# A change to a kernel

A Trainium2 kernel in raw Bass. Each change is traced through the code before it is run; then its result is given, and at the end why.

## The inputs

From the reference program:

~~~python
kernel_name = 'mk_prb_d4_jaxref_r8_e42a52'
~~~

The reference program's inputs, by name, type and shape:

~~~text
L0_attn_x: float32 [4, 512, 256]
L0_attn_A: float32 [256, 64]
L0_attn_B: float32 [256, 64]
L0_attn_C_w: float32 [256, 256]
L0_attn_C_b: float32 [256]
L0_attn_D_w: float32 [256, 256]
L0_attn_D_b: float32 [256]
L0_attn_log_delta: float32 [256]
L0_ffn_in_gamma: float32 [256]
L0_ffn_in_beta: float32 [256]
L0_ffn_agg_w: float32 [256, 256]
L0_ffn_agg_b: float32 [256]
L0_ffn_pn_gamma: float32 [256]
L0_ffn_pn_beta: float32 [256]
L0_ffn_d1_w: float32 [256, 1024]
L0_ffn_d1_b: float32 [1024]
L0_ffn_d2_w: float32 [1024, 256]
L0_ffn_d2_b: float32 [256]
L0_ffn_bc_w: float32 [256, 256]
L0_ffn_bc_b: float32 [256]
L0_ffn_gate_w: float32 [256, 256]
L0_ffn_gate_b: float32 [256]
L0_ffn_out_gamma: float32 [256]
L0_ffn_out_beta: float32 [256]
L1_ffn_gate_w: float32 [32, 256]
L1_ffn_gate_b: float32 [32]
L1_ffn_w_gate: float32 [32, 256, 128]
L1_ffn_b_gate: float32 [32, 128]
L1_ffn_w_up: float32 [32, 256, 128]
L1_ffn_b_up: float32 [32, 128]
L1_ffn_w_down: float32 [32, 128, 256]
L1_ffn_b_down: float32 [32, 256]
L2_attn_Wq: float32 [256, 1024]
L2_attn_Wk: float32 [256, 1024]
L2_attn_Wv: float32 [256, 2048]
L2_attn_Wg: float32 [256, 2048]
L2_attn_Ws: float32 [256, 1024]
L2_attn_Wo: float32 [2048, 256]
L2_attn_g_norm_weight: float32 [128]
L2_ffn_ln1_w: float32 [256]
L2_ffn_ln2_w: float32 [256]
L2_ffn_kv_d_w: float32 [256, 64]
L2_ffn_q_d_w: float32 [256, 64]
L2_ffn_k_u_w: float32 [64, 128]
L2_ffn_v_u_w: float32 [64, 256]
L2_ffn_q_u_w: float32 [64, 128]
L2_ffn_rope_k_w: float32 [256, 128]
L2_ffn_rope_q_w: float32 [64, 128]
L2_ffn_o_w: float32 [256, 256]
L2_ffn_sh_gate: float32 [256, 128]
L2_ffn_sh_up: float32 [256, 128]
L2_ffn_sh_down: float32 [128, 256]
L2_ffn_r_gate: float32 [7, 256, 128]
L2_ffn_r_up: float32 [7, 256, 128]
L2_ffn_r_down: float32 [7, 128, 256]
L2_ffn_router_w: float32 [256, 7]
L2_ffn_router_b: float32 [7]
L3_attn_qkv: float32 [256, 768]
L3_attn_o_proj: float32 [256, 256]
L3_attn_gamma: float32 [256]
L3_attn_beta: float32 [256]
L3_ffn_gate_w: float32 [256, 8]
L3_ffn_w0: float32 [8, 256, 512]
L3_ffn_w1: float32 [8, 256, 512]
L3_ffn_wo: float32 [8, 512, 256]
L3_ffn_decoder_segment_ids: int32 [4, 256]
L3_ffn_decoder_positions: int32 [4, 256]
~~~

## The kernel

This version passes the check below. Parts that the changes do not touch are left out, as marked.

~~~python
from contextlib import ExitStack
import numpy as np
import concourse.bass as bass
from concourse import mybir
F32 = mybir.dt.float32
ALU = mybir.AluOpType
ACT = mybir.ActivationFunctionType
AX = mybir.AxisListType
P = 128
ROW = 260
B, T, D = 4, 512, 256
TOK = B * T
TILES = TOK // P
DC = D // P
GROUPS = TILES // 2
TB = T // P
NEG = -1e30
C_ID, C_TRI, C_NEG, C_BLK, C_EVEN, C_HALF, C_ONE, C_COUNT = 0, 128, 256, 384, 512, 514, 530, 531
# ... lines 19 to 28 left out
    def __init__(self, eng, sem, base=0, total=None):
        self.eng, self.sem, self.base, self.total, self.n = eng, sem, base, total, 0
# ... lines 31 to 36 left out
def wait_apart(eng, sem, value, waited):
    eng.wait_ge(sem, value)
    eng.sem_inc(waited, 1)
class Stage:
    def __init__(self, nc, keep, scope, name):
        self.nc, self.keep, self.scope, self.name = nc, keep, scope, name
    def sem(self, name):
        handle = self.nc.alloc_semaphore(name=f"{self.name}_{name}")
        self.keep.append(handle)
        return handle
    def sb(self, name, shape):
        return self.scope.enter_context(self.nc.sbuf_tensor(f"{self.name}_{name}", shape, F32))
# ... lines 49 to 52 left out
    def ps(self, name, shape):
        return self.scope.enter_context(self.nc.psum_tensor(f"{self.name}_{name}", shape, F32))
# ... lines 55 to 59 left out
def split_matmul(pe, out, left, right, start, stop, **kw):
    for k, (a, b) in enumerate(((left.hi, right.hi), (left.hi, right.lo), (left.lo, right.hi))):
        ins = pe.matmul(out, a, b, start=start and k == 0, stop=stop and k == 2, **kw)
# ... lines 63 to 73 left out
def on_all_partitions(row, n):
    return row.unsqueeze(0).to_broadcast([n] + list(row.shape))
# ... lines 76 to 80 left out
    sem = st.sem
# ... lines 82 to 124 left out
class Normalise:
    BANKS = 4
    BY_DVE = 0
    def __init__(self, st, core, src, tok_out, out_T, eps, rms=False, gain=None, shift=None, also_load=None, ring=4,
                 turned=None, parts=2, row=None, banks=None):
        self.core, self.src, self.tok_out, self.out_T, self.eps, self.rms = core, src, tok_out, out_T, eps, rms
# ... lines 131 to 135 left out
            own_row = st.sb("row", [P, ring, D])
            row = [own_row[:, k, :] for k in range(ring)]
        self.row = row
# ... lines 139 to 156 left out
    def sync(self, sp):
        for k, w in enumerate((self.gain, self.shift)):
# ... lines 159 to 162 left out
    def part_stats(self, dve, part):
        raw, tiles = self.raw, slice(part * self.PER, (part + 1) * self.PER)
# ... lines 165 to 206 left out
    def part_power(self, pool, part):
        tiles = slice(part * self.PER, (part + 1) * self.PER)
# ... lines 209 to 214 left out
    def tile_turn(self, pe, t):
        pe.wait_ge(self.rows_ready, t + 1)
        before, by_act = t - len(self.banks), TILES - self.BY_DVE
# ... lines 218 to 221 left out
        for c in range(DC):
            ins = pe.transpose(self.bank(t)[:, c * P:(c + 1) * P], self.row_of(t)[:, c * P:(c + 1) * P], self.core.ident)
# ... lines 224 to 234 left out
    def tile_out(self, act, t):
        act.wait_ge(self.rows_turned, t + 1)
        out, turned = col_group(self.out_T, t // 2, t % 2), self.bank(t)[:, 0:D]
        if not self.n_gain:
            act.activation(out, turned.rearrange("p (c q) -> p c q", c=DC), ACT.Copy).then_inc(self.rows_taken, 1)
            return
        for c in range(DC):
# ... lines 242 to 244 left out
            else:
                ins = act.activation(out[:, c, :], turned[:, c * P:(c + 1) * P], ACT.Copy, scale=self.gs[:, 0, c:c + 1])
# ... lines 247 to 265 left out
class NormaliseSplit(Normalise):
    BEHIND, AT = 3, 8
    def __init__(self, st, core, src, tok_out, dst, eps, w):
        Normalise.__init__(self, st, core, src, tok_out, None, eps, also_load=w.load_first)
# ... lines 270 to 286 left out
    def scalar(self, act):
        w = self.w
        for t in range(TILES):
            if t == self.AT:
                act.wait_ge(w.arrived[0], 96)
                act.activation(w.parts.hi[:, 0, :], w.raw[:, 0, :], ACT.Copy).then_inc(w.hi_ready, B)
            act.wait_ge(self.rows_turned, t + 1)
            act.activation(col_group(self.dst.hi, t // 2, t % 2),
                           self.bank(t)[:, 0:D].rearrange("p (c q) -> p c q", c=DC), ACT.Copy).then_inc(self.hi_out, 1)
# ... lines 296 to 306 left out
class MixWeights:
# ... lines 308 to 317 left out
    def load(self, sp):
# ... lines 319 to 321 left out
        for k, n in enumerate(("L0_attn_C_b", "L0_attn_D_b", "L0_ffn_gate_b", "L0_ffn_bc_b", "L0_attn_log_delta")):
            sp.dma_start(self.cols[:, k, :], in_chunks(dram[n]), allow_slow_non_contiguous=True
                         ).then_inc(self.small_in, 16)
        for k, n in enumerate(("in_gamma", "in_beta", "agg_b", "pn_gamma", "pn_beta", "d2_b")):
# ... lines 326 to 331 left out
        for k, n in enumerate("AB"):
# ... lines 333 to 337 left out
        for k, n in enumerate(("L0_ffn_out_gamma", "L0_ffn_out_beta")):
            sp.dma_start(self.out_norm[:, k, :], on_all_partitions(dram[n], P)).then_inc(self.out_in, 16)
def layer0_mix(nc, st, core, w, gsT, gateT, last_rows, also_store):
    sem = st.sem
# ... lines 342 to 364 left out
    with nc.Block() as block:
# ... lines 366 to 370 left out
        def _(pe):
# ... lines 372 to 391 left out
            def turn_rows(n, src):
                for c in range(DC):
                    ins = pe.transpose(turned[:, B * c:B * c + B], src[:, c * P:(c + 1) * P], core.ident[0:B, 0:B])
                ins.then_inc(s["t_turned"], 1)
            def strip(j):
                return slice(32 * j, 32 * j + 32)
# ... lines 398 to 412 left out
            for b in range(KS):
# ... lines 414 to 419 left out
                for c in range(DC):
                    for j in range(4):
                        ins = pe.matmul(p_up[strip(j), :], tT[:, c, :], w.up[:, c, 2 * j * P:2 * (j + 1) * P],
                                        start=(c == 0), stop=(c == DC - 1), skip_group_check=True)
# ... lines 424 to 428 left out
                for n in range(2):
                    ins = pe.transpose(hidden_turned[:, n * P:(n + 1) * P], hidden[:, n * P:(n + 1) * P], core.ident)
# ... lines 431 to 435 left out
                for k in range(2):
                    for j in range(4):
                        ins = pe.matmul(p_down[strip(j), :], hT[:, k, strip(j)], w.down[:, 2 * j + k, :],
                                        start=(k == 0), stop=(k == 1), skip_group_check=True)
# ... lines 440 to 458 left out
        def _(act):
# ... lines 460 to 479 left out
            for b in range(KS):
# ... lines 481 to 487 left out
                act.activation(partial[:], p_down, ACT.Copy).then_inc(s["partial_copied"], 1)
# ... lines 489 to 492 left out
        def _(pool):
            for n in range(KS + 1):
# ... lines 495 to 502 left out
                for g in range(k * GROUPS // SHIFTS, (k + 1) * GROUPS // SHIFTS):
                    x = core.x[:, 2 * g:2 * g + 2, :]
                    pool.tensor_tensor(x, x, w.out_norm[:, 1, :].unsqueeze(1).to_broadcast([P, 2, D]), ALU.add
                                       ).then_inc(s["x_shifted"], 1)
        @block.vector
        def _(dve):
# ... lines 509 to 550 left out
            choose(dve.tensor_tensor(pick[:], core.ident[:, 0:B], core.ident[:, 32:32 + B], ALU.add))
            choose(dve.tensor_tensor(pick[:], pick[:], core.ident[:, 64:64 + B], ALU.add))
            choose(dve.tensor_tensor(pick[:], pick[:], core.ident[:, 96:96 + B], ALU.add))
# ... lines 554 to 572 left out
            dve.tensor_tensor(core.bcT[:], to_all.rearrange("p (c b) -> p c b", b=B),
                              cols[:, 3, :].unsqueeze(2).to_broadcast([P, DC, B]), ALU.add).then_inc(s["bc_done"], 1)
def layer0_join(nc, st, core, w, gsT, gateT):
    sem = st.sem
    y, gain = core.xn, w.out_norm[:, 0, :]
    SLOTS, HALF = 4, TILES // 2
    diag = st.sb("diag", [P, DC + DC * B, P])
    row = st.sb("row", [P, SLOTS, D])
    raw = st.sb("raw", [P, TILES, 6])
    mean, var, rstd = (st.sb(n, [P, TILES]) for n in ("mean", "var", "rstd"))
    sums, ff = st.ps("sums", [P, SLOTS, 512]), st.ps("ff", [P, SLOTS, 512])
    names = "diag_ready sums_back ff_back rows_copied x_added y_ready stats dve_step var_ready rstd_ready gained added".split()
    s = {n: sem(n) for n in names}
    with nc.Block() as block:
        @block.scalar
        def _(act):
            for c in range(DC):
                act.activation(diag[:, c, :], core.ident, ACT.Copy, scale=core.ab_sum[:, c:c + 1]
                               ).then_inc(s["diag_ready"], 1)
            for b in range(B):
                for c in range(DC):
                    act.activation(diag[:, DC * (b + 1) + c, :], core.ident, ACT.Copy, scale=core.bcT[:, c, b:b + 1]
                                   ).then_inc(s["diag_ready"], 1)
            for t in range(TILES):
# ... lines 597 to 599 left out
                act.activation(row[:, t % SLOTS, :], sums[:, t % SLOTS, 0:D], ACT.Copy).then_inc(s["rows_copied"], 1)
        @block.tensor
        def _(pe):
            for t in range(TILES):
# ... lines 604 to 608 left out
                for out, src, first, ready in ((sums, gsT, 0, s["sums_back"]), (ff, gateT, DC * (b + 1), s["ff_back"])):
# ... lines 610 to 614 left out
        def _(pool):
            for half in range(2):
                tiles = slice(half * HALF, (half + 1) * HALF)
# ... lines 618 to 625 left out
        def _(dve):
            do = Steps(dve, s["dve_step"])
            for half in range(2):
                tiles = slice(half * HALF, (half + 1) * HALF)
# ... lines 630 to 638 left out
                me, mo, m, x = raw[:, tiles, 1], raw[:, tiles, 4], mean[:, tiles], var[:, tiles]
                do(dve.tensor_tensor(x, me, mo, ALU.subtract))
                do(dve.tensor_tensor(x, x, x, ALU.mult))
                do(dve.scalar_tensor_tensor(out=x, in0=raw[:, tiles, 2], scalar=4.0 / D, in1=x, op0=ALU.mult,
                                            op1=ALU.add))
                do(dve.scalar_tensor_tensor(out=x, in0=raw[:, tiles, 5], scalar=4.0 / D, in1=x, op0=ALU.mult,
                                            op1=ALU.add))
                dve.tensor_scalar(x, x, 0.25, 1e-6, ALU.mult, ALU.add).then_inc(s["var_ready"], 1)
                do(dve.tensor_tensor(m, me, mo, ALU.add))
                do(dve.tensor_scalar(m, m, 0.5, None, ALU.mult))
            def add(t):
                dve.wait_ge(s["gained"], t + 1)
                dve.wait_ge(s["rstd_ready"], t // HALF + 1)
                dve.wait_ge(s["x_added"], t + 1)
                dve.scalar_tensor_tensor(out=core.x[:, t, :], in0=y[:, t, :], scalar=rstd[:, t:t + 1],
                                         in1=core.x[:, t, :], op0=ALU.mult, op1=ALU.add).then_inc(s["added"], 1)
            for t in range(TILES):
                dve.scalar_tensor_tensor(out=y[:, t, :], in0=y[:, t, :], scalar=mean[:, t:t + 1], in1=gain,
                                         op0=ALU.subtract, op1=ALU.mult).then_inc(s["gained"], 1)
                if t:
                    add(t - 1)
            add(TILES - 1)
class Attention1:
    HD, H2, PAD = 16, 8, 32
    def __init__(self, st, core, slots, bank4):
        HD, H2, PAD = self.HD, self.H2, self.PAD
        self.core, self.slots = core, slots
        self.keys, self.e = st.sb("keys", [P, 2, DC, P]), st.sb("e", [P, 2, H2, P])
        self.vals, self.sums = st.sb("vals", [P, 2, H2, PAD]), st.sb("sums", [P, 2, DC, P])
# ... lines 668 to 676 stand in the diff
    def sync(self, sp):
        self.slots.load_rest(sp)
    def gpsimd(self, pool):
        pool.memset(self.vals[:], 1.0).then_inc(self.ones, 1)
# ... lines 681 to 687 stand in the diff
            pe.wait_ge(self.keys_ready, 2 * g + p + 1)
            if not first:
                pe.wait_ge(self.exp_ready, 2 * g + p)
            for c, j in heads:
                rows = self.keys[32 * j:32 * j + 32, p, c, :]
# ... lines 693 to 705 stand in the diff
            pe.wait_ge(self.tile_done, 2 * g + p + 1)
            for c in range(DC):
                ins = pe.transpose(self.po[:, p, 1, c, :], self.sums[:, p, c, :], self.core.ident)
            ins.then_inc(self.out_ready, 1)
        pe.sem_inc(self.summed, 2)
        pe.sem_inc(self.out_ready, 2)
        scores(0, 0, first=True)
        scores(0, 1)
        values(0, 0)
        for g in range(GROUPS - 1):
            scores(g + 1, 0)
            values(g, 1)
            back(g, 0)
            scores(g + 1, 1)
            values(g + 1, 0)
            back(g, 1)
        values(GROUPS - 1, 1)
        back(GROUPS - 1, 0)
        back(GROUPS - 1, 1)
    def scalar(self, act):
        core, HD = self.core, self.HD
        def key_rows(g, p):
            act.activation(self.keys[:, p, :, :], col_group(core.xnT, g, p), ACT.Copy,
                           scale=core.consts[:, C_EVEN + p:C_EVEN + p + 1]).then_inc(self.keys_ready, 1)
        def value_rows(g, p):
            act.wait_ge(self.summed, 2 * g + p + 1)
            act.activation(self.vals[:, p, :, 0:HD],
                           self.own(core.xn[:, bass.ds(2 * g + p, 1), :].rearrange("q t d -> q (t d)"), p),
                           ACT.Copy).then_inc(self.vals_ready, 1)
        def weights(g, p):
            act.wait_ge(self.scores_ready, 2 * g + p + 1)
            act.activation(self.e[:, p, :, :].rearrange("q (c j) k -> q j c k", c=DC), self.ps[:, :, p, :, :], ACT.Exp,
                           scale=HD ** -0.5).then_inc(self.exp_ready, 1)
        def copy_sums(g, p):
            act.wait_ge(self.summed, 2 * g + p + 3)
            act.wait_ge(self.out_ready, 2 * g + p + 1)
            act.activation(self.sums[:, p], self.po[:, p, 0], ACT.Copy).then_inc(self.sums_copied, 1)
        act.sem_inc(self.sums_copied, 2)
        key_rows(0, 0)
        key_rows(0, 1)
        act.wait_ge(self.ones, 1)
        value_rows(0, 0)
        weights(0, 0)
        value_rows(0, 1)
        for g in range(GROUPS - 1):
            key_rows(g + 1, 0)
            weights(g, 1)
            copy_sums(g, 0)
            value_rows(g + 1, 0)
            key_rows(g + 1, 1)
            weights(g + 1, 0)
            copy_sums(g, 1)
            value_rows(g + 1, 1)
        weights(GROUPS - 1, 1)
        copy_sums(GROUPS - 1, 0)
# ... lines 761 to 770 stand in the diff
            o = self.po[:, p, 1].rearrange("q c (j d) -> q (c j) d", d=self.PAD)
            dve.reciprocal(self.inv[:, p, :], o[:, :, HD]).then_inc(self.inv_ready, 1)
            dve.wait_ge(self.inv_ready, n + 1)
            dve.tensor_tensor(self.part[:, p, :, :], o[:, :, 0:HD],
                              self.inv[:, p, :].unsqueeze(2).to_broadcast([P, H2, HD]), ALU.mult
                              ).then_inc(self.scaled, 1)
            dve.wait_ge(self.scaled, n + 1)
            x = self.own(core.x[:, bass.ds(n, 1), :].rearrange("q t d -> q (t d)"), p)
# ... lines 779 to 790 stand in the diff
class AbcWeights:
    WQ, WV = 3 * DC * P, 3 * DC * P + 2 * DC * 2 * P
    WC = WV + 2 * D
    def __init__(self, st, dram, raw):
        self.dram, self.PV = dram, 2 * P
        self.raw, self.parts = raw, st.sb_parts("w", [P, 2, self.WC])
        self.arrived, self.hi_ready, self.split = [st.sem("w0_in"), st.sem("w1_in")], st.sem("w_hi"), st.sem("w_split")
    def qks(self, t, slot):
        return t[:, slot, 0:self.WQ].rearrange("p (k c n) -> p k c n", k=3, c=DC)
    def vg(self, t, slot):
        return t[:, slot, self.WQ:self.WV].rearrange("p (k c n) -> p k c n", k=2, c=DC)
    def out(self, t, slot):
        return t[:, slot, self.WV:self.WC].rearrange("p (h n) -> p h n", h=2)
    def load(self, sp, slot, hp):
        for k, n in enumerate(("Ws", "Wq", "Wk")):
            sp.dma_start(self.qks(self.raw, slot)[:, k, :, :],
                         in_chunks(self.dram["L2_attn_" + n])[:, :, bass.ds(hp * P, P)]
                         ).then_inc(self.arrived[slot], 16)
        for k, n in enumerate(("Wv", "Wg")):
            sp.dma_start(self.vg(self.raw, slot)[:, k, :, :],
                         in_chunks(self.dram["L2_attn_" + n])[:, :, bass.ds(hp * self.PV, self.PV)]
                         ).then_inc(self.arrived[slot], 16)
        sp.dma_start(self.out(self.raw, slot), in_chunks(self.dram["L2_attn_Wo"])[:, bass.ds(hp * 2, 2), :]
                     ).then_inc(self.arrived[slot], 16)
    def load_first(self, sp):
        for slot in range(2):
            self.load(sp, slot, slot)
def layer2_abc(nc, st, core, dram, a, w, aT, w2):
    sem = st.sem
# ... lines 820 to 823 left out
    ones = core.consts[:, C_ONE:C_ONE + 1].to_broadcast([P, T])
# ... lines 825 to 837 left out
    on = st.sb("on", [P, 2, NCH, DV])
# ... lines 839 to 845 left out
    names = ("once_in q_ready k_ready s_ready v_ready g_ready q_copied k_copied s_clipped e_ready "
             "c_ready r_ready v_copied tanh_ready gate_ready k_turned e_turned k_tok_ready e_tok_ready "
             "scores_ready sm_ready hk_sums hk_step ok_ready lgT_ready lg_turned hv_sums hv_step logit_step ex_ready "
# ... lines 849 to 852 left out
    row = [x[:, 0, c, :] for x in (v, gate) for c in range(NCH)]
# ... lines 854 to 857 left out
    BEFORE = {"s": ("gate_ready", 2, 0, 0), "k": ("k_tok_ready", 1, 0, 0), "q": ("hv_step", 3, 0, 0),
# ... lines 859 to 878 left out
    with nc.Block() as block:
        @block.sync
        def _(sp):
            sp.dma_start(gnorm[:], dram["L2_attn_g_norm_weight"].unsqueeze(1),
# ... lines 883 to 891 left out
        def _(pool):
# ... lines 893 to 896 left out
            def unit(u, k, first, last):
# ... lines 898 to 908 left out
                pool.tensor_tensor(gated_by(k), gated_by(k),
                                   rstd[:].rearrange("t (h c) -> t c h", h=2).unsqueeze(3).to_broadcast(
# ... lines 911 to 914 left out
        def _(pe):
            def ring_free(name, u):
                by, per, step, own = BEFORE[name]
                if own or u:
# ... lines 919 to 942 left out
            def turn(fill, src, need, done, u):
                ring_free(fill, u)
                pe.wait_ge(s[need], per_unit.get(need, 1) * (u + 1))
                for t in range(NCH):
                    ins = pe.transpose(bank(fill)[:, t * P:(t + 1) * P], src[:, t * P:(t + 1) * P], core.ident)
                ins.then_inc(s[done], 1)
            def scores(u, k):
# ... lines 950 to 953 left out
                for c in range(NCH):
                    for h in range(2):
                        rows, cols = slice(DK * h, DK * h + DK), slice(c * P, (c + 1) * P)
                        ins = pe.matmul(pst[:, h, c, :], kT[rows, k % 2, cols], qT[rows, k % 2, cols],
                                        start=True, stop=True)
                ins.then_inc(s["scores_ready"], 1)
            def chunk_sums(u, k):
# ... lines 961 to 964 left out
                for c in range(3):
                    for h in range(2):
                        m = slice(DK * h, DK * h + DK)
# ... lines 968 to 977 left out
            def turn_out(u):
                pe.wait_ge(s["on_ready"], u + 1)
                for h in range(2):
                    for c in range(NCH):
                        ins = pe.transpose(pde[:, h, c * P:(c + 1) * P], on[:, h, c, :], core.ident)
# ... lines 983 to 994 left out
            def ok(u, k):
                pe.wait_ge(s["sm_ready"], 2 * (u + 1))
                pe.wait_ge(s["hk_step"], 3 * (u + 1))
                for c in range(1, NCH):
                    for h in range(2):
                        m = slice(DK * h, DK * h + DK)
                        pe.matmul(pc[m, c * P:(c + 1) * P], hk[m, c - 1, :], qT[m, k % 2, c * P:(c + 1) * P],
                                  start=(c == 1), stop=False, skip_group_check=True)
                for c in range(NCH):
                    for h in range(2):
                        m = slice(DK * h, DK * h + DK)
                        ins = pe.matmul(pc[m, c * P:(c + 1) * P], e_tok[:, k % 2, c, m], sm[:, h, c, :], start=False,
                                        stop=(c == NCH - 1), skip_group_check=True)
                ins.then_inc(s["ok_ready"], 1)
            def turn_logits(u):
                pe.wait_ge(s["lgT_ready"], u + 1)
                for t in range(NCH):
                    ins = pe.transpose(pc[:, t * P:(t + 1) * P], lgT[:, t * P:(t + 1) * P], core.ident)
                ins.then_inc(s["lg_turned"], 1)
            def turn_w(u):
                pe.wait_ge(s["wt_ready"], u + 1)
                for t in range(NCH):
                    ins = pe.transpose(pc[:, t * P:(t + 1) * P], wt[:, t, :], core.ident)
                ins.then_inc(s["w_turned"], 1)
            def weights(u, k):
# ... lines 1020 to 1022 left out
                for c in range(NCH):
                    for h in range(2):
                        rows, cols = slice(DK * h, DK * h + DK), slice(c * P, (c + 1) * P)
# ... lines 1026 to 1028 left out
                for c in range(1, NCH):
                    for h in range(2):
                        rows = slice(DK * h, DK * h + DK)
                        pe.matmul(pov[:, h, c, :], wT[rows, c * P:(c + 1) * P], hv[rows, c - 1, :],
                                  start=(c == 1), stop=False, skip_group_check=True)
            def ov(u, k):
                for h in range(2):
                    pe.wait_ge(s["am_ready"], 2 * u + h + 1)
                    for c in range(NCH):
                        ins = pe.matmul(pov[:, h, c, :], am[:, h, c, :], v[:, k % 2, c, DV * h:DV * h + DV],
                                        start=False, stop=(c == NCH - 1), skip_group_check=True)
# ... lines 1040 to 1082 left out
        def _(act):
            act.preload_act_table(ACT.Exp)
            act.wait_ge(s["once_in"], 16)
            def split_weights(slot, loads):
                act.wait_ge(w_in[slot], loads)
                act.activation(w_in_parts.hi[:, slot, :], w_raw[:, slot, :], ACT.Copy).then_inc(w_hi, B)
            def copy(ready, n, out, in_, done, **kw):
                act.wait_ge(s[ready], n)
                act.activation(out, in_, ACT.Copy, **kw).then_inc(s[done], 1)
# ... lines 1092 to 1107 left out
            def emit(u):
                act.wait_ge(s["o_turned"], u + 1)
                act.activation(oT.hi[:], pde[:], ACT.Copy, scale=gnorm[:, 0:1]).then_inc(s["oT_ready"], 1)
# ... lines 1111 to 1150 left out
        def _(dve):
            tri8 = core.tri.unsqueeze(1).to_broadcast([P, NCH, P])
# ... lines 1153 to 1159 left out
            def project_c(u, k):
                dve.wait_ge(s["e_ready"], u + 1)
                dve.tensor_tensor_scan(rT[:, k % 2], ones, eT[:, k % 2], 0.0, ALU.mult, ALU.add
                                       ).then_inc(s["c_ready"], 1)
            def project_r(u, k, half):
                cols = slice(half * (T // 2), (half + 1) * (T // 2))
                dve.wait_ge(s["c_ready"], u + 1)
                dve.reciprocal(rT[:, k % 2, cols], rT[:, k % 2, cols]).then_inc(s["r_ready"], 1)
            def project_g(u, k, half):
                c = slice(2 * half, 2 * half + 2)
# ... lines 1170 to 1173 left out
            def mask(ready, dst, done, u):
                dve.wait_ge(s[ready], u + 1)
                for h in range(2):
                    dve.tensor_tensor(dst[:, h], pst[:, h], tri8, ALU.mult).then_inc(s[done], 1)
# ... lines 1178 to 1215 left out
            def unit(u, k, first, last):
                n, kn = u + 1, (k + 1) % PER
                mask("scores_ready", sm, "sm_ready", u)
# ... lines 1219 to 1239 left out
                do(dve.tensor_tensor(heads8(lg[:]), heads8(chunks(pc[:])), mx[:].unsqueeze(2).to_broadcast([P, 8, DK]),
# ... lines 1241 to 1247 left out
                dve.tensor_tensor(heads8(wt[:]), heads8(ex[:]), den[:].unsqueeze(2).to_broadcast([P, 8, DK]),
# ... lines 1249 to 1256 left out
                mask("am_sums", am, "am_ready", u)
# ... lines 1258 to 1278 left out
        at = 0
# ... lines 1280 to 1298 left out
def layer2_attention(nc, st, core, dram, aT, w, also_load):
    sem = st.sem
    H, LAT, HD = 16, 64, 16
# ... lines 1302 to 1309 left out
    mask = st.scope.enter_context(nc.sbuf_tensor(st.name + "_mask", [P, 5, P], r32))
# ... lines 1311 to 1319 left out
    names = ("zeros mask_ready low_ready rot_ready v_ready low_copied rot_taken rot_done spread v_copied "
             "sums_ready max_turned s_ready t_ready reduced peak peaks_ready shifted exp_ready masked sums_copied "
             "o_back inv_ready o_ready o_turned oT_ready y_ready y_added pool_waited").split()
# ... lines 1323 to 1339 left out
    for g in range(G + 2):
        for pair in range(2):
            behind = g - 2 if pair == 0 else g - 1
            for k_s, k_t in BESIDE:
                if g < G:
                    place(("s", g, pair, k_s), "reduced")
                if 0 <= behind < G:
                    place(("t", behind, 1 - pair, k_t), "exp_ready")
                if pair == 0 and k_s == BESIDE[0][0] and 1 <= g <= G:
                    place(("peaks", g - 1), "shifted")
        if g >= 2:
            place(("sums", g - 2), "sums_copied")
    for b in range(B + 2):
        if b < B:
            for half in range(2):
                place(("back", b, half), "o_ready")
# ... lines 1356 to 1371 left out
    def strip(j):
        return slice(32 * j, 32 * j + 32)
    with nc.Block() as block:
        @block.tensor
        def _(pe):
# ... lines 1377 to 1381 left out
            def project(b):
# ... lines 1383 to 1388 left out
                for o_ in range(DC):
                    cols = slice(o_ * P, (o_ + 1) * P)
# ... lines 1391 to 1407 left out
            def scores(ps, g, k, n, i):
                (b, c, p), (q, k0, k1, at) = of(g), S_PIECES[k[1]][n]
                j = 2 * k[0] + i
                return pe.matmul(ps[:, i, at:at + k1 - k0], qm[strip(j), p, c, b * T + q * P:b * T + (q + 1) * P],
                                 keys[strip(j), p, c, b * T + k0:b * T + k1], start=(n == 0), stop=(k[1] > 0),
                                 skip_group_check=True)
            def turned(ps, g, k, n, i):
                (b, c, p), (kb, at) = of(g), T_PIECES[k[1]][n]
                j = 2 * k[0] + i
                return pe.matmul(ps[:, i, at:at + T - kb * P], keys[strip(j), p, c, b * T + kb * P:b * T + (kb + 1) * P],
                                 qm[strip(j), p, c, b * T + kb * P:(b + 1) * T], start=(n == 0), stop=True,
                                 skip_group_check=True)
            def fill(g, pair, k_s, k_t):
# ... lines 1421 to 1431 left out
                if with_s and k_s[1] == 0:
                    for i in range(2):
                        last_s = pe.matmul(ps[:, i, :], mask[:, 0, :], mask[:, 1:5, :], start=False, stop=True,
                                           skip_group_check=True)
# ... lines 1436 to 1439 left out
            def values(g):
                b, c, p = of(g)
                po = free(("sums", g))[:, 0, :]
                for kb, done in ((0, 5), (1, 6), (3, 6), (2, 6)):
                    pe.wait_ge(s["masked"], 6 * g + done)
                    for j in range(4):
                        at = (8 * c + 2 * j + p) * VW
                        ins = pe.matmul(po[strip(j), kb * P:T], v[:, b, kb, at:at + 32],
                                        probs[:, g % 2, j, K_AT[kb]:K_AT[kb] + T - kb * P],
                                        start=(kb == 0), stop=(kb == 2), skip_group_check=True)
                ins.then_inc(s["sums_ready"], 1)
            def peaks(g):
                ps = free(("peaks", g))[:, 0, :]
                pe.wait_ge(s["peaks_ready"], g + 1)
                for q in range(TB):
                    ins = pe.transpose(ps[:, q * P:(q + 1) * P], nm[:, g % 2, q, :], core.ident)
                ins.then_inc(s["max_turned"], 1)
            def back(b):
                pe.wait_ge(s["sums_copied"], 4 * (b + 1))
                for half in range(2):
                    ps = free(("back", b, half))
                    for t in range(2):
                        at = b * T + (2 * half + t) * P
                        for k in range(4):
                            ins = pe.transpose(ps[:, t, k * P:(k + 1) * P], qm[:, k % 2, k // 2, at:at + P], core.ident)
                    ins.then_inc(s["o_back"], 1)
            def turn_o(b):
                pe.wait_ge(s["o_ready"], 2 * (b + 1))
                ps = free(("oT", b))
                for t in range(TB):
                    for c in range(DC):
                        ins = pe.transpose(ps[:, c, t * P:(t + 1) * P], o[:, b % 2, t, c * P:(c + 1) * P], core.ident)
# ... lines 1472 to 1483 left out
            for g in range(G + 2):
# ... lines 1485 to 1487 left out
                for pair in range(2):
                    for n, (k_s, k_t) in enumerate(BESIDE):
# ... lines 1490 to 1510 left out
        def _(pool):
# ... lines 1512 to 1525 left out
            for g in range(G):
                for n, (pair, k) in enumerate(T_ORDER):
                    pool.wait_ge(s["exp_ready"], 6 * g + n + 1)
# ... lines 1529 to 1531 left out
                    ins.then_inc(s["masked"], 1)
# ... lines 1533 to 1538 left out
        def _(act):
            act.preload_act_table(ACT.Exp)
            act.activation(mask[:, 0, :], core.ident, ACT.Copy).then_inc(s["mask_ready"], 1)
# ... lines 1542 to 1544 left out
            for b in range(B):
                act.wait_ge(s["low_ready"], b + 1)
                act.activation(low[:, b % 2, :], slot["low", b][:, 0, :], ACT.Copy).then_inc(s["low_copied"], 1)
# ... lines 1548 to 1551 left out
            def copy_sums(g):
                b, c, p = of(g)
                act.wait_ge(s["sums_ready"], g + 1)
                act.activation(qm[:, p, c, b * T:(b + 1) * T], slot["sums", g][:, 0, :], ACT.Copy
                               ).then_inc(s["sums_copied"], 1)
            act.wait_ge(s["spread"], 8 * B)
            for g in range(G):
                for n, (pair, k) in enumerate(T_ORDER):
                    act.wait_ge(s["t_ready"], 6 * g + n + 1)
                    w = 2 * P if k == 2 else T
                    act.activation(probs[:, g % 2, 2 * pair:2 * pair + 2, T_AT[k]:T_AT[k] + w],
                                   slot["t", g, pair, k][:, :, 0:w], ACT.Exp).then_inc(s["exp_ready"], 1)
# ... lines 1564 to 1566 left out
            for b in range(B):
                act.wait_ge(s["o_turned"], b + 1)
                act.activation(oT[:, b % 2], slot["oT", b], ACT.Copy).then_inc(s["oT_ready"], 1)
# ... lines 1570 to 1573 left out
        def _(dve):
# ... lines 1575 to 1619 left out
            def normalise_heads(b):
                for half in range(2):
# ... lines 1622 to 1624 left out
                    dve.reciprocal(inv[:, n % 2], ps[:, :, :, HD]).then_inc(s["inv_ready"], 1)
                    dve.wait_ge(s["inv_ready"], n + 1)
# ... lines 1627 to 1685 left out
def experts(nc, st, core, spec, aT, router, also_load):
    sem = st.sem
    E = spec.experts
    I = spec.gate.shape[2]
# ... lines 1690 to 1730 left out
    def first_hi(act):
        act.wait_ge(w_in[0], 48)
        for p in range(PIECES):
            cols = slice(p * PIECE, (p + 1) * PIECE)
            act.activation(w.hi[:, 0, cols], w_raw[:, 0, cols], ACT.Copy).then_inc(w_hi, 1)
# ... lines 1736 to 1746 left out
    py = st.ps("py", [P, 2, 4, D])
# ... lines 1748 to 1769 left out
    def choose(dve):
# ... lines 1771 to 1779 left out
        dve.sem_inc(y_taken, 1)
# ... lines 1781 to 1815 left out
    with nc.Block() as block:
# ... lines 1817 to 1827 left out
        def _(pe):
            pe.sem_inc(y_ready, RING)
            pe.wait_ge(router.loaded, 32)
            pe.wait_ge(router.padded, 1)
            for h in range(2):
                for c in range(DC):
                    for j in range(4):
                        g = 4 * h + j
                        ins = pe.matmul(turned[h][32 * j:32 * j + 32, :], router.w[:, c, :],
                                        aT[:, c, g * 2 * P:(g + 1) * 2 * P], start=(c == 0), stop=(c == DC - 1),
                                        skip_group_check=True)
# ... lines 1839 to 1881 left out
        def _(act):
            for tb in range(BLOCKS):
                if tb == BY_DVE:
                    for h in range(2):
                        act.wait_ge(turned_ready, h + 1)
                        act.activation(turned_sb[h], turned[h], ACT.Copy).then_inc(turned_copied, 1)
                act.activation(block_of(a.hi, tb), block_of(aT, tb), ACT.Copy).then_inc(a_hi, 1)
# ... lines 1889 to 1893 left out
            if swiglu:
                act.wait_ge(bias_in, 32)
                act.sem_inc(u_taken, 2)
            else:
                act.sem_inc(g_taken, 2)
            def split_hidden(i, k):
                act.wait_ge(raw_ready, i * STEPS + k + 3)
                act.activation(hidden.hi[:, k % RING, :], raw[:, k % 2, :], ACT.Copy).then_inc(hi_ready, 1)
            def split_weights(i, k, first):
# ... lines 1903 to 1907 left out
                act.activation(w.hi[:, u, cols], w_raw[:, u, cols], ACT.Copy).then_inc(w_hi, 1)
# ... lines 1909 to 1946 left out
        def _(dve):
            dve.sem_inc(y_taken, 1)
            dve.sem_inc(raw_ready, 2)
            dve.sem_inc(hidden_ready, 2)
# ... lines 1951 to 1953 left out
            if swiglu:
                dve.sem_inc(g_taken, 2)
# ... lines 1956 to 2006 left out
        self.E, self.K, self.I = spec.routed, spec.top, spec.gate.shape[2]
# ... lines 2008 to 2050 left out
class Slots1(Slots):
# ... lines 2052 to 2057 left out
    def place(self, st):
        E, I = self.E, self.I
# ... lines 2060 to 2083 left out
class Slots3(Slots):
    SHARES = ((0, 4), (4, 8), (8, 8), (8, 8))
    def round_gate(self, act, batch):
        for e in range(*self.SHARES[batch]):
            act.activation(self.gate_parts.hi[:, e, :], self.gate[:, e, :], ACT.Copy).then_inc(self.gate_rounded, 1)
# ... lines 2089 to 2119 left out
def slots_route(nc, st, core, r, aT, norm, beside=None, weights=None, send=None, then=None):
    sem = st.sem
# ... lines 2122 to 2140 left out
    at = scratch("at", E * TILES).rearrange(by_expert, e=E)
# ... lines 2142 to 2146 left out
    ones, behind = (st.scope.enter_context(nc.sbuf_tensor(st.name + "_" + n, [P, P], half_word))
                    for n in ("ones", "behind"))
    sofar_bank, place_bank = st.ps("sums", [P, 512]), st.ps("place", [P, 512])
    sums_rows = sofar_bank[:, 0:E * TILES]
    sums, place = (bank[:, 0:E * TILES].rearrange(by_expert, e=E) for bank in (sofar_bank, place_bank))
# ... lines 2152 to 2162 left out
    with nc.Block() as block:
# ... lines 2164 to 2173 left out
        def _(pool):
            pool.memset(ones[:], 1.0).then_inc(s["ones_ready"], 1)
# ... lines 2176 to 2192 left out
        def _(pe):
# ... lines 2194 to 2226 left out
            for h, tiles in enumerate(halves):
                pe.wait_ge(s["members"], h + 1)
                for left, out, done in ((ones, sums, "summed"), (behind, place, "ranked")):
                    for k in range(K):
                        ins = pe.matmul(out[:, :, tiles], left[:], hit[:, k, tiles, :].rearrange("p t e -> p e t"), start=(k == 0), stop=(k == K - 1),
                                        skip_group_check=True)
# ... lines 2233 to 2238 left out
        def _(act):
            def behind_tile(t):
                if STRIPS and t in (HALF + 2, TILES - 1):
                    h = t // (TILES - 1)
                    act.wait_ge(s["turned_ready"], h + 1)
                    act.activation(turned_sb, turned, ACT.Copy).then_inc(s["turned_copied"], 1)
# ... lines 2245 to 2258 left out
        def _(dve):
# ... lines 2260 to 2269 left out
            for h, tiles in enumerate(halves):
# ... lines 2271 to 2293 left out
                dve.sem_inc(s["members"], 1)
# ... lines 2295 to 2297 left out
            dve.wait_ge(s["summed"], len(halves))
# ... lines 2299 to 2339 left out
            if then is not None:
                dve.sem_inc(s["scratch_free"], 1)
# ... lines 2342 to 2351 left out
def slots_experts(nc, st, core, r):
    sem = st.sem
    spec, E, K, I, NB = r.spec, r.E, r.K, r.I, r.blocks
# ... lines 2355 to 2375 left out
    ph, py = st.ps("ph", [P, 2, 512]), st.ps("py", [P, 2, 512])
# ... lines 2377 to 2381 left out
    back_in = [sem(f"back_in{g}") for g in range(GROUPS)]
    with nc.Block() as block:
# ... lines 2384 to 2469 left out
        def _(act):
            act.preload_act_table(ACT.Silu)
            def copy_x(i):
# ... lines 2473 to 2475 left out
                act.activation(xT[:, i % 2, :], px[:, i % 2, :], ACT.Copy).then_inc(s["x_copied"], 1)
# ... lines 2477 to 2495 left out
            act.activation(cwT, ph[:, 0, :], ACT.Copy).then_inc(s["cw_copied"], 1)
# ... lines 2497 to 2518 left out
        def _(dve):
# ... lines 2520 to 2554 left out
            def find_rows(c):
                wait_landed(dve, c, range(FIRST))
                r.find_rows(find, dve, core, xb[:, c % XR, :, D:ROW], slice(c * CH, (c + 1) * CH), hits, turn, spare)
                dve.sem_inc(s["rows_found"], 1)
# ... lines 2559 to 2568 left out
def slots_experts3(nc, st, core, r, aT, out):
    sem = st.sem
    E, K, I, MC, NB = r.E, r.K, r.I, r.MC, r.blocks
# ... lines 2572 to 2582 left out
    px, ph, py = st.ps("px", [P, 512]), st.ps("ph", [P, 512]), st.ps("py", [P, 2, 512])
# ... lines 2584 to 2586 left out
    back_in, out_stored = [sem(f"back_in{g}") for g in range(GROUPS)], sem("out_stored")
    with nc.Block() as block:
        @block.sync
        def _(sp):
# ... lines 2591 to 2604 left out
            sp.wait_ge(out_stored, 32 * GROUPS)
# ... lines 2606 to 2677 left out
        def _(act):
# ... lines 2679 to 2687 left out
            def copy_y(b):
# ... lines 2689 to 2691 left out
                act.activation(yb[:, b % RING, :], py[:, b % 2, 0:D], ACT.Copy).then_inc(s["y_copied"], 1)
# ... lines 2693 to 2704 left out
        def _(dve):
# ... lines 2706 to 2725 left out
            for b in range(NB + 1):
                if b >= 1:
                    copy_h(b - 1)
                if b < NB:
# ... lines 2730 to 2734 left out
                    dve.sem_inc(s["rows_found"], 1)
            add_pairs(dve, core, r, landed, back_in, s["added"])
QB_ORDER = (3, 2, 1, 0)
class Attention3Weights:
# ... lines 2739 to 2750 left out
        for bank, left, right in ((banks[0], self.qkvT[:, 0:DC], self.qkvT[:, DC:2 * DC]),
                                  (banks[1], self.qkvT[:, 2 * DC:3 * DC], self.o)):
# ... lines 2753 to 2757 left out
    def scalar(self, act, banks):
# ... lines 2759 to 2762 left out
        act.activation(self.vo, banks[1].rearrange("p (c n) -> p c n", c=DC), ACT.Copy).then_inc(self.copied, 1)
def layer3_attention(nc, st, core, weights, aT, slots, sent):
    sem = st.sem
# ... lines 2766 to 2777 left out
        at = q * (q + 1) // 2 * P
        return pr[:, at:at + (q + 1) * P]
    def turned_share(k, first, end):
        at = (0, T, 2 * T - 2 * P, 3 * T - 4 * P)[k]
# ... lines 2782 to 2784 left out
    with nc.Block() as block:
        @block.gpsimd
        def _(pool):
# ... lines 2788 to 2793 left out
            for n in range((slots.PAIRS - sent) // PART):
                pool.wait_ge(s["scores_ready"], n + 1)
                slots.scatter(pool, core, sent + n * PART, sent + (n + 1) * PART)
        @block.tensor
        def _(pe):
# ... lines 2799 to 2816 left out
            def scores(b):
                here = aT[:, :, b * T:(b + 1) * T]
                pe.wait_ge(s["t_copied"], b + 1)
                if b >= 1:
                    pe.wait_ge(s["exp_ready"], TB * b)
                for q in QB_ORDER:
# ... lines 2823 to 2827 left out
                    ins.then_inc(s["scores_ready"], 1)
# ... lines 2829 to 2862 left out
        def _(act):
            act.preload_act_table(ACT.Exp)
            def copy_t(b):
                act.wait_ge(s["t_ready"], b + 1)
                if b >= 1:
                    act.wait_ge(s["scores_ready"], TB * b)
                act.activation(tT[:], pt[:], ACT.Copy).then_inc(s["t_copied"], 1)
            def exps(b):
                if b >= 1:
                    act.wait_ge(s["turned"], 3 * b)
                for k, q in enumerate(QB_ORDER):
                    act.wait_ge(s["max_ready"], TB * b + k + 1)
                    act.activation(share(q), score(q), ACT.Exp, bias=nmax[:, b % 2, q:q + 1],
                                   accum_out=total[:, b % 2, q:q + 1]).then_inc(s["exp_ready"], 1)
            copy_t(0)
            exps(0)
            for b in range(B):
# ... lines 2880 to 2884 left out
                act.activation(turned_share(0, 0, T), turned_to(0), ACT.Copy).then_inc(s["turned_copied"], 1)
# ... lines 2886 to 2891 left out
        def _(dve):
# ... lines 2893 to 2897 left out
            def maxima(b):
                for k, q in enumerate(QB_ORDER):
                    dve.wait_ge(s["scores_ready"], TB * b + k + 1)
# ... lines 2901 to 2905 left out
            def shares(b):
                for k, q in enumerate(QB_ORDER):
                    dve.wait_ge(s["exp_ready"], TB * b + k + 1)
                    dve.reciprocal(inv[:, b % 2, q:q + 1], total[:, b % 2, q:q + 1]).then_inc(s["inv_ready"], 1)
                    dve.wait_ge(s["inv_ready"], TB * b + k + 1)
# ... lines 2911 to 2934 left out
def build(nc, dram, out):
    with ExitStack() as keep:
        core, used, lasting = Core(), [], []
        def resident(name, shape):
            return keep.enter_context(nc.sbuf_tensor(name, shape, F32))
        core.x, core.rows = resident("x", [P, TILES, D]), resident("xn", [P, TILES, ROW])
        core.xn, core.marks = core.rows[:, :, 0:D], core.rows[:, :, D:ROW]
        core.consts = resident("consts", [P, C_END])
        core.ab_sum, core.bcT = resident("ab_sum", [P, DC]), resident("bcT", [P, DC, B])
        core.ident = core.consts[:, C_ID:C_ID + P]
        core.tri = core.consts[:, C_TRI:C_TRI + P]
        core.neg = core.consts[:, C_NEG:C_NEG + P]
        core.blk = core.consts[:, C_BLK:C_BLK + P]
# ... lines 2948 to 2950 left out
        def channel_major(scope, layer):
            return scope.enter_context(nc.sbuf_tensor(f"{layer}_xnT", [P, DC, TOK], F32))
# ... lines 2953 to 3074 left out
~~~

## The check

Each version is built for the chip and then run in the instruction-level simulator with its race detector on. The run must end, and the outputs must be finite and agree with the reference within bounds. A version can fail by a data race, a semaphore race, a deadlock, NaN or inf, wrong values, a read of memory that it has not written, or a refusal by the build. The simulator fills memory that was never written with NaN and refuses most reads of bytes that still belong to an earlier tile. The race detector takes semaphore waits and drains, with what follows from them, as order. Queue order serves between TensorE's matmuls and transposes, except in the row-tile case below; on another engine it does not order a compute instruction's write after an earlier compute instruction's read, whatever the distance. It also counts as data races, when nothing orders them, two engines on one PSUM bank and 32-partition quadrant, reads included; two matmuls from different row tiles of one tiling mode into one bank and quadrant; and two Pool instructions in which different Q7 cores both read or both write the same 16 partitions, the cores being counted from each operand's start partition. A wait on an engine's compute instruction covers its earlier compute instructions. Most reads of SBUF or PSUM bytes last written under another tensor's name are refused, padding included.

## Change 1, to the kernel above

~~~diff
--- before.py
+++ after.py
@@ -668,9 +668,9 @@
         self.inv, self.part = st.sb("inv", [P, 2, H2]), st.sb("part", [P, 2, H2, HD])
         self.ps = bank4[:].rearrange("q j (p c k) -> q j p c k", p=2, c=DC)
         self.po = st.ps("out", [P, 2, 2, DC, P])
-        (self.ones, self.keys_ready, self.vals_ready, self.scores_ready, self.exp_ready, self.masked, self.summed,
+        (self.ones, self.keys_ready, self.vals_ready, self.scores_ready, self.exp_ready, self.summed,
          self.sums_copied, self.out_ready, self.inv_ready, self.scaled, self.tile_done) = (st.sem(n) for n in (
-             "ones keys_ready vals_ready scores_ready exp_ready masked summed sums_copied out_ready inv_ready scaled "
+             "ones keys_ready vals_ready scores_ready exp_ready summed sums_copied out_ready inv_ready scaled "
              "tile_done").split())
     def own(self, t, p):
         return t.rearrange("q (h two d) -> q h two d", two=2, d=self.HD)[:, :, p, :]
@@ -681,7 +681,7 @@
     SENT = 8
     def wait_under_way(self, pool, n):
         if n >= 2:
-            pool.wait_ge(self.masked, 2 * (n - 2) + 1)
+            pool.wait_ge(self.exp_ready, 2 * (n - 2) + 1)
     def tensor(self, pe):
         heads = [(c, j) for c in range(DC) for j in range(4)]
         def scores(g, p, first=False):
@@ -693,13 +693,17 @@
                 ins = pe.matmul(self.ps[:, j, p, c, :], rows, rows, start=True, stop=True)
             ins.then_inc(self.scores_ready, 1)
         def values(g, p):
-            pe.wait_ge(self.masked, 2 * g + p + 1)
+            pe.wait_ge(self.exp_ready, 2 * g + p + 1)
             pe.wait_ge(self.vals_ready, 2 * g + p + 1)
             pe.wait_ge(self.sums_copied, 2 * g + p + 1)
             pe.wait_ge(self.tile_done, 2 * g + p + 1)
-            for h, (c, j) in enumerate(heads):
-                ins = pe.matmul(self.po[32 * j:32 * j + 32, p, 0, c, :], self.vals[:, p, h, :], self.e[:, p, h, :],
-                                start=True, stop=True)
+            for c in range(DC):
+                for k in range(4):
+                    for i in range(4):
+                        j = (i + k) % 4
+                        own = slice(32 * i, 32 * i + 32)
+                        ins = pe.matmul(self.po[32 * j:32 * j + 32, p, 0, c, own], self.vals[own, p, 4 * c + j, :],
+                                        self.e[own, p, 4 * c + j, own], start=True, stop=True, skip_group_check=True)
             ins.then_inc(self.summed, 1)
         def back(g, p):
             pe.wait_ge(self.sums_copied, 2 * g + p + 3)
@@ -761,10 +765,6 @@
         copy_sums(GROUPS - 1, 1)
     def vector(self, dve):
         core, HD, H2 = self.core, self.HD, self.H2
-        def mask(g, p):
-            dve.wait_ge(self.exp_ready, 2 * g + p + 1)
-            dve.tensor_tensor(self.e[:, p, :, :], self.e[:, p, :, :], core.blk.unsqueeze(1).to_broadcast([P, H2, P]),
-                              ALU.mult).then_inc(self.masked, 1)
         def finish(g, p):
             n = 2 * g + p
             dve.wait_ge(self.out_ready, n + 3)
@@ -779,12 +779,8 @@
             dve.tensor_tensor(x, x, self.part[:, p, :, :], ALU.add).then_inc(self.tile_done, 1)
             dve.wait_ge(self.tile_done, n + 3)
         dve.sem_inc(self.tile_done, 2)
-        mask(0, 0)
-        mask(0, 1)
         for g in range(GROUPS - 1):
-            mask(g + 1, 0)
             finish(g, 0)
-            mask(g + 1, 1)
             finish(g, 1)
         finish(GROUPS - 1, 0)
         finish(GROUPS - 1, 1)
~~~

### Trace

1. The hunks in order.
- Hunk 1 drops the semaphore `masked`.
- Hunk 2 moves the wait in `wait_under_way` from `masked` to `exp_ready`, with the same value `2 * (n - 2) + 1`.
- Hunk 3 makes `values` wait on `exp_ready`. It replaces 8 matmuls with K=128 by 32 matmuls with K=32, M=32, N=32. They write `po[32j:32j+32, p, 0, c, own]` and read `vals[own, p, 4c+j, :]` and `e[own, p, 4c+j, own]`.
- Hunk 4 removes `mask`: its wait on `exp_ready`, the multiply of `e` by `core.blk`, and the increment of `masked`.
- Hunk 5 removes the calls of `mask`.

2. Names. Both tuples lose one entry: 11 names unpack into 11 attributes, in matching order. Every printed use of `self.masked` is removed, so the unpacking builds.

3. The Pool wait. `weights` increments `exp_ready` once per (g, p), in the order (0,0), (0,1), (1,0), ..., up to 16. `mask` counted `masked` in the same order to the same total. Each value reachable before is reachable now, slightly earlier. The caller of `wait_under_way` is left out, so what it paces is not shown.

4. The wait in `values`. `values(0,0)` needs `exp_ready >= 1`, given by `weights(0,0)`. `values(0,1)` needs 2, given by `weights(0,1)`. `values(3,0)` needs 7, and `values(7,1)` needs 16, given by the last `weights(7,1)`. Only ScalarE increments `exp_ready`, so each value names one instruction. The read of `e[:, p]` follows its write.

5. Can `weights(g+1, p)` overwrite `e[:, p]` while `values(g, p)` reads it? `weights(1,0)` waits `scores_ready >= 3`, posted by the last matmul of `scores(1,0)`. On PE `values(0,0)` precedes `scores(1,0)`, and a wait on an engine's compute instruction covers its earlier compute instructions. `weights(1,1)` waits for 4, from `scores(1,1)`, which follows `values(0,1)`. The line `act.wait_ge(self.scores_ready, 2 * g + p + 1)` closes this on every trip.

6. Waits lost with `mask`. VectorE no longer waits on `exp_ready`. `finish` keeps `out_ready >= n + 3` before it reads `po[:, p, 1]` and `tile_done >= n + 3` after it writes `x`. It touches neither `e` nor `ps`. PE's waits on `vals_ready`, `sums_copied` and `tile_done` are unchanged, and VectorE now waits on fewer things, so no new cycle forms. `values(0,0)` meets `sums_copied >= 1` and `tile_done >= 1` from the two initial increments of 2.

7. Operand legality. `vals[own, p, h, :]` is 32 partitions by `PAD` = 32 columns, and `e[own, p, h, own]` is 32 partitions by 32 columns. Both start at partition 32i, so the row tile is i. The output starts at PSUM partition 32j, so the column tile is j. Positions 0/32/64/96 fit the rule in the Trainium skill, "TensorE: Matmul & The Clock Gate". The head index agrees too: `heads` gave h = 4c + j. Both operands were written under their names, `vals` by the memset and `value_rows`, `e` by `weights`.

8. Coverage and values. For each c the pairs (i, j) cover all 16 combinations, so all 128 partitions by 128 columns of `po[:, p, 0, c]` are written before `copy_sums` reads them. Each matmul has `start=True`, which clears written-bits and leaves data, and each overwrites its own columns. Column block i sums over partitions 32i..32i+31 only. This equals the masked sum if `core.blk` is block-diagonal in blocks of 32. The construction of `blk` is left out, so the arithmetic is not decided here.

9. Banks. `po` is `[P, 2, 2, DC, P]` fp32, which is 2·2·2·128 = 1024 values, or 4096 bytes a partition. One p takes 2·2·128·4 = 2048 bytes, one bank. Within `values(g, p)`, c=0 uses bytes 0..511 and c=1 uses bytes 512..1023 of the same bank. All 32 matmuls therefore write bank p, and only j picks the quadrant.

10. The loop by hand for `values(0,0)`, c=0, listing row tile i and quadrant j.
- k=0: (0→0), (1→1), (2→2), (3→3).
- k=1: (0→1), (1→2), (2→3), (3→0).
- k=2: (0→2), (1→3), (2→0), (3→1).
- k=3: (0→3), (1→0), (2→1), (3→2).

Within one k the four matmuls land in different quadrants. Across k, quadrant 1 is written by row tile 1 (matmul 2), row tile 0 (matmul 5), row tile 3 (matmul 12) and row tile 2 (matmul 15). Quadrant 0 gets row tiles 0, 3, 2, 1. c=1 repeats the pattern in the same bank, and so does `values(7,1)` in bank 1.

11. Is anything placed between matmul 2 and matmul 5? The four waits stand before the loop, and the only increment, `ins.then_inc(self.summed, 1)`, follows the last matmul. No wait or drain separates the k rounds, so queue order is all there is. The check accepts queue order between TensorE instructions except across row tiles. It also names two matmuls from different row tiles of one tiling mode into one bank and quadrant as a data race. All 32 share the 32×32 mode. The columns differ (32..63 against 0..31), but the Trainium skill, "PSUM — Partial Sum Buffer", says a different address in the same bank and quadrant still collides. It also says software must synchronise different row tiles writing one bank. The rotation spaces the conflicting pair three instructions apart, and distance is not order.

12. Does `scores` show this pattern to be safe? There `ps[:, j, p, c, :]` has shape order `q j (p c k)`, so row tile j writes slice j of `bank4`, 512 values wide. Each row tile has its own slice there. The old `values` used all 128 rows, a single row tile. The new loop is the first here to send four row tiles into one bank and quadrant. `skip_group_check=True` orders nothing.

13. Neighbours on PE. `back(g, p)` writes `po[:, p, 1]` in the same bank after `sums_copied >= 2g+p+3`. That follows `copy_sums`, which waits on `summed`, so the transposes come after the new matmuls complete. `values(g+1, p)` waits `tile_done >= 2g+p+3`, after `finish(g, p)` has read that bank. Both pairs are ordered by semaphores.

14. Weighing. Semaphore counts, coverage and operand positions hold. The block size of `blk` is unseen and would only matter at the final comparison. The conflict of steps 10 and 11 is present on every schedule and arises in the first call, `values(0,0)`, at the fifth matmul against the second, in bank p=0, quadrant 1. The forecast is a data race between row tiles on one PSUM bank and quadrant.

Verdict before the run: it fails with a data race (chance of passing: 7 in 100).

### Result

The version failed with a data race.

~~~text
PsumBankConflict: PSUM bank conflict (core 0): PE WRITE(a1_out) and the earlier PE WRITE(a1_out) both use PSUM bank 4, partitions 32-63, and nothing orders them: the earlier instruction is PE instruction #324 and engine PE is only synchronized with PE instructions through #314. PSUM collision: two Tensor Engine matmuls from different row tiles (stationary operands at SBUF partitions 32 and 0, tiling mode 32x32) write the same PSUM bank quadrant (partitions 32-63 and 32-63) without ordering. The PE array runs different row tiles of one tiling mode concurrently; on trn2 this is NRT error 1004 (PSUM_COLLISION) at 4 or more fp32 columns per matmul and silently wrong sums at 1-2 columns.
Prior Instruction I-1568 :  PE Matmult out=[dt.float32@a1_out_set+32800:[[1024, 32], [1, 32]]] in=[dt.float32@a1_e_set+65696:[[2048, 32], [1, 32]], dt.float32@a1_vals_set+16416:[[512, 32], [1, 32]]] start_tensor_calc=True stop_tensor_calc=True tile_size=(32, 32) tile_position=(32, 32) 
Current Instruction I-1571 :  PE Matmult out=[dt.float32@a1_out_set+32768:[[1024, 32], [1, 32]]] in=[dt.float32@a1_e_set+128:[[2048, 32], [1, 32]], dt.float32@a1_vals_set+32:[[512, 32], [1, 32]]] start_tensor_calc=True stop_tensor_calc=True tile_size=(32, 32) tile_position=(0, 32) 
~~~

## Trying a fix

Steps 10 and 11 found this fault. PE #324, at `tile_position=(32, 32)`, and current I-1571, at (0, 32), are matmuls 2 and 5: both write bank 4, partitions 32-63, while PE is synchronized only through #314. A repair must complete each `k` round before the next; separate banks would need more PSUM.

~~~diff
--- before.py
+++ after.py
@@ -669,7 +669,7 @@
         self.ps = bank4[:].rearrange("q j (p c k) -> q j p c k", p=2, c=DC)
         self.po = st.ps("out", [P, 2, 2, DC, P])
-        (self.ones, self.keys_ready, self.vals_ready, self.scores_ready, self.exp_ready, self.summed,
+        (self.ones, self.keys_ready, self.vals_ready, self.scores_ready, self.exp_ready, self.rounds, self.summed,
          self.sums_copied, self.out_ready, self.inv_ready, self.scaled, self.tile_done) = (st.sem(n) for n in (
-             "ones keys_ready vals_ready scores_ready exp_ready summed sums_copied out_ready inv_ready scaled "
+             "ones keys_ready vals_ready scores_ready exp_ready rounds summed sums_copied out_ready inv_ready scaled "
              "tile_done").split())
     def own(self, t, p):
@@ -698,6 +698,9 @@
             pe.wait_ge(self.sums_copied, 2 * g + p + 1)
             pe.wait_ge(self.tile_done, 2 * g + p + 1)
-            for c in range(DC):
-                for k in range(4):
+            for k in range(4):
+                if k:
+                    ins.then_inc(self.rounds, 1)
+                    pe.wait_ge(self.rounds, 3 * (2 * g + p) + k)
+                for c in range(DC):
                     for i in range(4):
                         j = (i + k) % 4
~~~

Within a round each quadrant receives one row tile, for both values of `c`. The wait on the last matmul of a round covers its earlier ones. `values` runs in order of 2g+p, so three increments per call give `3 * (2 * g + p) + k` exactly, ending at 48. The new semaphore takes the place of `masked`. The remaining risk is the unseen block size of `core.blk`, which could still give wrong values; 32 is likely. Chance of passing: 88 in 100.

The patched version passed the check.

The run confirms that three completion waits per `values` call clear the fault, and that the result agrees with the reference; a 32-wide `core.blk` was a guess at a left-out line, and the patched version was not run on a chip. The patch cures the fault and keeps the change, but gives up overlap between rounds. "A repair must complete each `k` round" is too strong: a bank for each row tile would also remove the conflict, and a wait is needed only on the earlier matmuls from another row tile in the same bank and quadrant.

## Why change 1 failed

The deciding rule stands in the message and in the Trainium skill, "PSUM — Partial Sum Buffer": different row tiles may not write one bank and quadrant at once, and software must synchronise them. Before the change, `values` contracted over all 128 partitions, one row tile, so queue order sufficed.

A chip would be harmed too: that page measured error 1004 at 4 or more fp32 columns, and these matmuls write 32. This kernel on a chip: not run.

The trace in hindsight. Steps 10 and 11 decided it, with the bank sum of step 9, and they hold.

Step 8 left the block size of `core.blk` open; the patched version also contracts over `own` alone and agrees with the reference within bounds, which settles it for the check. Step 3 rested on the left-out caller of `wait_under_way`; the patched version keeps that wait on `exp_ready` and passes. Step 12 rested on the left-out shape of `bank4`, and the patch leaves `scores` alone. Step 12's "`skip_group_check=True` orders nothing" had no printed source; the failing run bears it out, since the flag stood on both matmuls. The trace named no second fault, and none showed once this one was mended.

To carry over. When a full-depth matmul is split into 32-row tiles, list row tile, bank and output quadrant for every matmul between two waits.
